# A change to a kernel

A Trainium2 kernel in raw Bass. Each change is traced through the code before it is run; then its result is given, and at the end why.

## The inputs

From the reference program:

~~~python
kernel_name = 'mk_seq_preln_d1_jaxref_r8_92be91'
_drawn_inputs = setup_inputs
def setup_inputs(seed: int=0):
    np.random.seed(seed)
    _w = jnp.asarray
    def _L0_attn_setup():
        import jax, jax.numpy as jnp
        import numpy as np
        B, L, D = (2, 256, 256)
        H, HK = (32, 8)
        HD = D // H
        W = 128
        key = jax.random.key(seed)
        ks = jax.random.split(key, 5)
        s = 1.0 / np.sqrt(D).astype(np.float32)
        return {'x': jax.random.normal(ks[0], (B, L, D), jnp.float32), 'wq': jax.random.normal(ks[1], (D, D), jnp.float32) * s, 'wk': jax.random.normal(ks[2], (D, HK * HD), jnp.float32) * s, 'wv': jax.random.normal(ks[3], (D, HK * HD), jnp.float32) * s, 'wo': jax.random.normal(ks[4], (D, D), jnp.float32) * s}
    _L0_attn_in = _L0_attn_setup()
    def _L0_ffn_setup():
        import jax, jax.numpy as jnp
        import numpy as np
        E, TOPK, H, I, NSH = (8, 2, 256, 640, 2)
        B, S = (2, 128)
        key = jax.random.key(seed)
        ks = jax.random.split(key, 8)
        sc = 0.02
        return {'x': jax.random.normal(ks[0], (B, S, H), dtype=jnp.float32), 'w_router': jax.random.normal(ks[1], (E, H), dtype=jnp.float32), 'wg': jax.random.normal(ks[2], (E, I, H), dtype=jnp.float32) * sc, 'wu': jax.random.normal(ks[3], (E, I, H), dtype=jnp.float32) * sc, 'wd': jax.random.normal(ks[4], (E, H, I), dtype=jnp.float32) * sc, 'sg': jax.random.normal(ks[5], (NSH, I, H), dtype=jnp.float32) * sc, 'su': jax.random.normal(ks[6], (NSH, I, H), dtype=jnp.float32) * sc, 'sd': jax.random.normal(ks[7], (NSH, H, I), dtype=jnp.float32) * sc}
    _L0_ffn_in = _L0_ffn_setup()
    _d = {'L0_attn_x': _L0_attn_in['x'], 'L0_attn_wq': _L0_attn_in['wq'], 'L0_attn_wk': _L0_attn_in['wk'], 'L0_attn_wv': _L0_attn_in['wv'], 'L0_attn_wo': _L0_attn_in['wo'], 'L0_ffn_w_router': _L0_ffn_in['w_router'], 'L0_ffn_wg': _L0_ffn_in['wg'], 'L0_ffn_wu': _L0_ffn_in['wu'], 'L0_ffn_wd': _L0_ffn_in['wd'], 'L0_ffn_sg': _L0_ffn_in['sg'], 'L0_ffn_su': _L0_ffn_in['su'], 'L0_ffn_sd': _L0_ffn_in['sd']}
    _x0 = _d['L0_attn_x']
    _d['L0_attn_x'] = jax.random.normal(jax.random.fold_in(jax.random.key(seed), 1), (2, 1024, 256), dtype=_x0.dtype)
    del _x0
    return _d
def setup_inputs(seed=0):
    import zlib
    import numpy as np
    out = dict(_drawn_inputs(seed))
    spreads = {}
    factors = {'L0_ffn_w_router': 3.41, 'L0_ffn_wg': 2.991, 'L0_ffn_wu': 2.963, 'L0_ffn_wd': 2.961}
    for name, (base, spread) in spreads.items():
        noise = np.random.default_rng([zlib.crc32(name.encode()), seed]).standard_normal(out[name].shape)
        drawn = base * np.exp(spread * noise) if base else spread * noise
        out[name] = jnp.asarray(drawn.astype(out[name].dtype))
    for name, factor in factors.items():
        out[name] = (out[name] * factor).astype(out[name].dtype)
    return out
~~~

## The kernel

This version passes the check below. Parts that the changes do not touch are left out, as marked.

~~~python
from contextlib import ExitStack
import numpy as np
import concourse.bass as bass
from concourse import mybir
P = 128
B, L, D = 2, 1024, 256
T = B * L
NT = T // P
H, KV, HD = 32, 8, 8
REP = H // KV
BAND = 128
E, TOPK, I, NSH = 8, 2, 640, 2
KD = D // P
KI = I // P
NC = 4
CT = T // NC
TPC = CT // P
NG = B * KV
# ... lines 19 to 24 left out
PARTS = 3
ROWS = PARTS * PARTS * HD
SHIFT_ROWS = 2
PARTNERS = (3, 2, 2)
PAIR_ROWS = HD * sum(PARTNERS)
HALF = P // 2
# ... lines 31 to 46 left out
QC, KT = L // 512, L // P
# ... lines 48 to 59 left out
def source_of(a):
    return a * KT
def below_of(a):
    return a * KT + 1
def own_of(a):
    return a * KT + 2
# ... lines 66 to 72 left out
def buffers():
    buf, turn = [], [0, 1, 2]
    for k in range(UNITS):
        if k % KT == 3 and k // KT in (1, 3):
# ... lines 77 to 89 left out
def value_order():
    order, at = [], [[] for _ in range(UNITS)]
    for a in range(QP):
        x = a * KT
        for j, units in ((x + 3, (x + 1, x + 3)), (x + 6, (x,)), (x + 7, (x + 2, x + 4)), (x + 9, (x + 5, x + 6)), (x + 11, (x + 7,))):
            order += units
            back, j = divmod(j, UNITS)
# ... lines 97 to 104 left out
VALUE_NO, VALUES_AT = value_order()
# ... lines 106 to 112 left out
def build(nc, x, wq, wk, wv, wo, wr, wexp, wsh, out):
    q_scr = nc.dram_tensor("q_scr", [PARTS, NG, HD, REP * L], BF16).ap()
    k_scr = nc.dram_tensor("k_scr", [PARTS, NG * HD, L], BF16).ap()
    shift_scr = nc.dram_tensor("shift_scr", [NG, SHIFT_ROWS, REP * KT, P], BF16).ap()
    w_scr = nc.dram_tensor("w_scr", [E * BLOCKS, P, 2, BW], F32).ap()
    o_scr = nc.dram_tensor("o_scr", [QC, NG, REP, 2 * HD, CT], F32).ap()
    xn_scr = nc.dram_tensor("xn_scr", [T + P, D], F32).ap()
    ctx = ExitStack()
    with ctx:
        def sb(name, shape, dt=F32):
            return ctx.enter_context(nc.sbuf_tensor(name, shape, dt))[tuple(slice(None) for _ in shape)]
        def sem(name):
            return ctx.enter_context(nc.semaphore(name))
        xres = sb("xres", [P, NT, D])
        ident = sb("ident", [P, P])
        stats = sb("stats", [P, TPC, 6])
        meanvar = sb("meanvar", [P, TPC, 2])
        rstd = sb("rstd", [P, TPC])
        wo_sb = sb("wo_sb", [P, KD, D])
        wr_sb = sb("wr_sb", [P, KD, E])
        logits = sb("logits", [P, NT, E])
        rt = sb("rt", [P, 10, NT, E])
        per_t = sb("per_t", [P, 8, NT])
        per_e = sb("per_e", [P, 6, E])
        token_less_T = sb("token_less_T", [P, NT])
        slot_w = sb("slot_w", [P, NTILE])
        slot_from = sb("slot_from", [P, NTILE], I32)
        slot_to = sb("slot_to", [P, NTILE], I32)
        slot_f = sb("slot_f", [P, NTILE])
        row_no = sb("row_no", [P, NTILE])
        column = sb("column", [P, P])
        now_from = sb("now_from", [P, 2], I32)
        now_to = sb("now_to", [P, 2], I32)
        tile_ef = sb("tile_ef", [P, NTILE])
        tile_slot = sb("tile_slot", [P, NTILE], I32)
        tile_need = sb("tile_need", [P, NTILE], I32)
        tile_after = sb("tile_after", [P, NTILE], I32)
        tile_first = sb("tile_first", [P, NTILE])
        adds_before = sb("adds_before", [P, NTILE])
        last_pairs = sb("last_pairs", [P, 1], I32)
        tile_end = sb("tile_end", [P, E], I32)
        steps = sb("steps", [P, NTILE])
        tile_starts = sb("tile_starts", [P, NTILE + 1])
        prio = sb("prio", [P, NT, E])
# ... lines 157 to 162 stand in the diff
        WSLOT = 2 * WEXP
        ARENA = 29952
        fence = sb("fence", [P, 2 * WSLOT + ARENA])
        start = nc.sbuf_base - 4 * (2 * WSLOT + ARENA)
        def at(name, shape, dt, word):
            return nc.alloc_sbuf_tensor_at(name, shape, dt, offset=start + 4 * word)[tuple(slice(None) for _ in shape)]
# ... lines 169 to 173 left out
        hsh = at("hsh", [P, HR, 2, CT], F32R, 2 * WSLOT + HSH)
        w_staged = wr_all[:, 1, 1:3]
        parts = at("parts", [P, 2, 3, PARTS, CT], BF16, 0)
# ... lines 177 to 182 left out
        prob = carve(RING * REP * QW).rearrange("p (c h q) -> p c h q", c=RING, h=REP)
        ring_end = top[0]
        top[0] = 0
        xn1 = carve(2 * TPC * D).rearrange("p (s t d) -> p s t d", s=2, d=D)
        x1T = carve(2 * KD * CT).rearrange("p (s k t) -> p s k t", s=2, k=KD)
        rem = carve(2 * 3 * CT).rearrange("p (s m t) -> p s m t", s=2, m=3)
        assert top[0] <= ring_end
        top[0] = 0
        gqst = carve(REP * L // 2).bitcast(BF16).rearrange("p (h q) -> p h q", h=REP)
        gkst = carve(L // 2).bitcast(BF16)
        top[0] = WSLOT
        xnc = carve(TPC * D).rearrange("p (t d) -> p t d", d=D)
        xTc = carve(KD * CT).rearrange("p (k t) -> p k t", k=KD)
# ... lines 196 to 202 left out
        pos_hot = [xres[:, TPC:3 * TPC, :].rearrange("p t d -> p (t d)").rearrange("p (t q) -> p t q", t=NT),
                   carve(NT * P).rearrange("p (t q) -> p t q", t=NT)]
        top[0] = HSH + HR * 2 * CT
        gsh = carve(2 * CT).rearrange("p (s t) -> p s t", s=2)
        hsf = carve(2 * CT).rearrange("p (s t) -> p s t", s=2)
        top[0] = ring_end
        wq_sb = carve(KD * D).rearrange("p (k n) -> p k n", k=KD)
        wk_sb = carve(KD * KV * HD).rearrange("p (k n) -> p k n", k=KD)
        wv_sb = carve(KD * KV * HD).rearrange("p (k n) -> p k n", k=KD)
        after_w = top[0]
        bandmask = carve((2 * KT - 1) * P)
        maxjunk = carve(2 * L).rearrange("p (s k) -> p s k", s=2)
        after_masks = top[0]
        top[0] = ring_end
        numer = carve(KD * CT).rearrange("p (k t) -> p k t", k=KD)
        denom = carve(KD * CT).rearrange("p (k t) -> p k t", k=KD)
# ... lines 219 to 223 left out
        vaug = carve(NG * KT * 32).rearrange("p (g t c) -> p g t c", g=NG, t=KT)
        vst = carve(2 * KT * 32).rearrange("p (s t c) -> p s t c", s=2, t=KT)
        qst = carve(2 * REP // 2 * L // 2).bitcast(BF16).rearrange("p (s h q) -> p s h q", s=2, h=REP // 2)
        kst = carve(2 * L // 2).bitcast(BF16).rearrange("p (s k) -> p s k", s=2)
        rowmax = carve(REP * KT)
        headsum = carve(2 * 32 // 2).bitcast(BF16).rearrange("p (w c) -> p w c", w=2)
        squares = carve(2 * 3 * CT // 2).bitcast(BF16).rearrange("p (s m t) -> p s m t", s=2, m=3)
        norms = carve(NC)
# ... lines 232 to 235 left out
        ones_row = carve(P)
        shift = carve(SHIFT_ROWS * P // 2).bitcast(BF16).rearrange("p (a q) -> p a q", a=SHIFT_ROWS)
        zero = carve(D)
        assert top[0] <= ARENA - QC * 512
        top[0] = ARENA - QC * 512
        osb = carve(QC * 512).rearrange("p (s q) -> p s q", s=QC)
        xsb = xres[:, 0:2, :]
# ... lines 243 to 249 left out
        ps = ctx.enter_context(nc.psum_tensor("ps", [P, 8, 512], F32))[:, :, :]
        w_in, const = sem("w_in"), sem("const")
        dve_step, pool_step = sem("dve_step"), sem("pool_step")
        a_xn, a_tp, a_xT, a_proj, a_v, a_vsb = (sem(n) for n in ("a_xn", "a_tp", "a_xT", "a_proj", "a_v", "a_vsb"))
        a_p0, a_rem, a_p1, a_p2 = (sem(n) for n in ("a_p0", "a_rem", "a_p1", "a_p2"))
        qk_stored = [sem("qk_stored0"), sem("qk_stored1")]
        shift_stored = sem("shift_stored")
        m_in, m_scores, m_free, m_t, m_shift = (sem(n) for n in ("m_in", "m_scores", "m_free", "m_t", "m_shift"))
        m_step = sem("m_step")
        st_in = [sem("st_in0"), sem("st_in1")]
        s_ready, s_free, masked, p_free, acc_free = (sem(n) for n in ("s_ready", "s_free", "masked", "p_free", "acc_free"))
        v_staged, merged, keep_ready = sem("v_staged"), sem("merged"), sem("keep_ready")
        o_stored = [sem("o_stored0"), sem("o_stored1")]
        c_in, c_oT, c_proj, c_xn, c_kept, c_tp = (sem(n) for n in ("c_in", "c_oT", "c_proj", "c_xn", "c_kept", "c_tp"))
        c_xT, c_xTc, c_lg, c_lsb = (sem(n) for n in ("c_xT", "c_xTc", "c_lg", "c_lsb"))
        r_exp, r_sel, r_rank, r_hot, r_table, r_tiles, r_index = (sem(n) for n in (
            "r_exp", "r_sel", "r_rank", "r_hot", "r_table", "r_tiles", "r_index"))
        w_raw, w_stored = [sem("w_raw0"), sem("w_raw1")], [sem("w_stored0"), sem("w_stored1")]
        w_hi, w_split, w_ready = sem("w_hi"), sem("w_split"), sem("w_ready")
        w_loaded = [sem(f"w_loaded{n}") for n in range(WSLOTS)]
        c_xlo, s_hi, s_split, e_xlo, e_hThi, r_pos, r_pos_hot, r_place = (sem(n) for n in (
            "c_xlo", "s_hi", "s_split", "e_xlo", "e_hThi", "r_pos", "r_pos_hot", "r_place"))
        s_gu, s_act, s_hid, s_down, s_out = (sem(n) for n in ("s_gu", "s_act", "s_hid", "s_down", "s_out"))
        e_in = [sem("e_in0"), sem("e_in1")]
        e_tx, e_xT, e_gu, e_act, e_hid, e_th, e_hT, e_mm, e_y = (sem(n) for n in (
            "e_tx", "e_xT", "e_gu", "e_act", "e_hid", "e_th", "e_hT", "e_mm", "e_y"))
# ... lines 276 to 281 stand in the diff
        x_in = [sem(f"x_in{c}") for c in range(NC)]
        a_sq, a_norm, u_norm, u_top, u_root, u_row, u_bias, u_flag = (sem(n) for n in (
            "a_sq", "a_norm", "u_norm", "u_top", "u_root", "u_row", "u_bias", "u_flag"))
        u_shift, u_step, a_normax = sem("u_shift"), sem("u_step"), sem("a_normax")
        band_ready = sem("band_ready")
        N_FIRST = 4
        N_CONST = 13
        A_LN = 2 * TPC + 1 + TPC - 1
        A_DVE = A_LN
        C_DVE = 4 + TPC + 2 * TPC + 1 + TPC - 1
# ... lines 292 to 295 left out
        def wait_apart(eng, what, value):
            eng.wait_ge(what, value)
            eng.sem_inc(apart, 1)
        def layernorm(eng, src, dst, base, n0, xn_done, round_):
            n = n0
            for t in range(TPC):
                nc.vector.bn_stats(stats[:, t, :], src(t)).then_inc(dve_step, 1)
                n += 1
            for t in range(TPC):
                wait_apart(eng, dve_step, base + n0 + t + 1)
                nc.vector.bn_aggr(meanvar[:, t, :], stats[:, t, :]).then_inc(dve_step, 1)
                n += 1
            eng.wait_ge(dve_step, base + n)
            nc.vector.tensor_scalar(rstd[:, :], meanvar[:, :, 1], EPS, None, ALU.add).then_inc(ln_var, 1)
            eng.wait_ge(ln_sd, round_)
            nc.vector.reciprocal(rstd[:, :], rstd[:, :]).then_inc(dve_step, 1)
            n += 1
            eng.wait_ge(dve_step, base + n)
            for t in range(TPC):
                last = nc.vector.tensor_scalar(dst(t), src(t), meanvar[:, t, 0:1], rstd[:, t:t + 1],
                                               ALU.subtract, ALU.mult)
                if t < TPC - 1:
# ... lines 318 to 321 left out
        LEAST_PAIRS = TOPK * T // P // 2
        def for_pairs(eng, ahead, body):
            pairs = eng.value_load(last_pairs[0:1, 0:1], min_val=LEAST_PAIRS - 2, max_val=NTILE // 2 - 2)
            with eng.Fori(0, LEAST_PAIRS - ahead) as i:
                body(i)
            with eng.Fori(LEAST_PAIRS - ahead, NTILE // 2 - ahead) as i:
# ... lines 328 to 348 stand in the diff
                                 q_scr[:, ds(n, 1)].rearrange("a o d x -> (o d) a x")).then_inc(m_in, 16)
                    sp.dma_start(gkst[r * 24:(r + 1) * 24, :],
                                 k_scr[r, ds(n * HD, HD), :].unsqueeze(1).to_broadcast([HD, PARTS, L])) \
# ... lines 352 to 358 stand in the diff
                            .then_inc(st_in[s], 16)
                        sp.dma_start(kst[r0:r0 + m * HD, s, :],
# ... lines 361 to 373 stand in the diff
                    sp.wait_ge(const, N_CONST)
                    for n in range(2):
                        load_stack(n, n)
# ... lines 377 to 383 stand in the diff
            sp.wait_ge(u_flag, 1)
            with sp.If(sp.value_load(flag[0:1, 0:1], min_val=0, max_val=1) > 0):
                for qc in range(QC):
                    sp.wait_ge(qk_stored[qc], B * QK_STORE + FIRST)
                with sp.Fori(0, NG) as n:
                    sp.wait_ge(m_scores, n * (REP * KT) + FIRST)
                    load_all_products(n)
                    sp.wait_ge(m_shift, n + 1 + FIRST)
                    sp.dma_start(shift_scr[ds(n, 1)].rearrange("o a r q -> r (o a) q"), shift[0:REP * KT, :, :]) \
# ... lines 393 to 407 stand in the diff
            def store_acc(n, qc):
                sp.wait_ge(acc_free, n * QC + (2 + qc + 1))
                for h in range(REP):
                    sp.dma_start(o_scr[qc, ds(n, 1), h, :, :].rearrange("o r t -> (o r) t"),
                                 osb[32 * h:32 * h + 2 * HD, qc, :]).then_inc(o_stored[qc], 16)
            def load_raw(n, blocks, first):
# ... lines 414 to 440 left out
            for qc in range(QC):
                sp.wait_ge(qk_stored[qc], B * QK_STORE + FIRST)
# ... lines 443 to 448 left out
            def load_sums(c):
                b, qc = divmod(c, QC)
                for k in range(KD):
                    for part, dst in ((0, numer), (1, denom)):
                        n0 = b * KV + k * (KV // 2)
                        sp.dma_start(dst[:, k, :], o_scr[qc, n0:n0 + KV // 2, :, part * HD:(part + 1) * HD, :]
                                     .rearrange("n h d t -> (n h) d t")).then_inc(c_in, 16)
            sp.wait_ge(o_stored[0], 16 * REP * KV + FIRST)
            load_sums(0)
            group_io(NG - 1, 1, False, False, False)
            for c in range(1, NC):
                b, qc = divmod(c, QC)
                sp.wait_ge(o_stored[qc], 16 * REP * KV * (b + 1) + FIRST)
# ... lines 462 to 464 left out
            for qc in range(QC):
                sp.wait_ge(o_stored[qc], 16 * REP * NG + FIRST)
            for p in range(2):
                sp.wait_ge(w_stored[p], 16 * SPLIT_PAIRS + FIRST)
            def load_expert(e):
# ... lines 470 to 474 left out
                sp.sem_inc(w_ready, 1)
            load_expert(0)
            def store_rows(c):
                sp.wait_ge(s_out, c * TPC + TPC + FIRST)
                sp.dma_start(out[c * CT:(c + 1) * CT, :].rearrange("(t p) d -> p t d", p=P),
                             xres[:, c * TPC:(c + 1) * TPC, :]).then_inc(row_out[c], 16)
            for c in range(NC - 1):
                store_rows(c)
            sp.wait_ge(c_lsb, NC + FIRST)
            sp.wait_ge(c_kept, 16 * NC + FIRST)
# ... lines 485 to 489 left out
            store_rows(NC - 1)
# ... lines 491 to 500 left out
        def _(pool):
            n = [0]
            def step(ins):
                n[0] += 1
                ins.then_inc(pool_step, 1)
                pool.wait_ge(pool_step, n[0])
            step(nc.gpsimd.memset(ident[:, :], 0.0))
            nc.gpsimd.affine_select(out=ident[:, :], in_=ident[:, :], compare_op=ALU.not_equal, fill=1.0, base=0,
                                    pattern=[[-1, P]], channel_multiplier=1).then_inc(ident_ready, 1)
            nc.gpsimd.memset(zero[:, :], 0.0).then_inc(zero_ready, 1)
            pool.wait_ge(zero_ready, 1)
            for p, rows in enumerate((xn_scr, out)):
                pool.dma_start(rows[T:T + P, :], zero).then_inc(e_added[p], 16)
            step(nc.gpsimd.memset(headsum[:, :, :], 1.0))
            for w, rows in enumerate((REP * HD, HD)):
                step(nc.gpsimd.affine_select(out=headsum[:, w, :], in_=headsum[:, w, :], compare_op=ALU.is_ge, fill=0.0,
                                             base=0, pattern=[[-rows, 32]], channel_multiplier=1))
# ... lines 518 to 527 stand in the diff
                                    pattern=[[1, P]], channel_multiplier=-1).then_inc(const, 1)
            nc.gpsimd.memset(onesb[:, :], 1.0).then_inc(const, 1)
            nc.gpsimd.iota(steps[:, :], [[1, NTILE]], base=0, channel_multiplier=0,
                           allow_small_or_imprecise_dtypes=True).then_inc(const, 1)
            nc.gpsimd.memset(tile_first[:, :], 1.0).then_inc(const, 1)
            nc.gpsimd.iota(adds_before[:, :].rearrange("p (i a) -> p i a", a=2), [[16, NTILE // 2], [16, 2]], base=0,
                           channel_multiplier=0, allow_small_or_imprecise_dtypes=True).then_inc(const, 1)
            nc.gpsimd.iota(row_no[:, :], [[0, NTILE]], base=0, channel_multiplier=1,
                           allow_small_or_imprecise_dtypes=True).then_inc(const, 1)
            nc.gpsimd.iota(column[:, :], [[1, P]], base=0, channel_multiplier=0,
                           allow_small_or_imprecise_dtypes=True).then_inc(const, 1)
            nc.gpsimd.iota(token_less_T[:, :], [[P, NT]], base=-T, channel_multiplier=1,
                           allow_small_or_imprecise_dtypes=True).then_inc(const, 1)
            nc.gpsimd.iota(tile_starts[:, :], [[P, NTILE + 1]], base=0, channel_multiplier=0,
                           allow_small_or_imprecise_dtypes=True).then_inc(const, 1)
            for p in range(2):
# ... lines 544 to 549 stand in the diff
                                         base=(KT - 1) * P, pattern=[[-1, wide]], channel_multiplier=1))
            nc.gpsimd.affine_select(out=bandmask[:, :], in_=bandmask[:, :], compare_op=ALU.is_ge, fill=0.0,
                                    base=BAND - (KT - 1) * P, pattern=[[1, wide]], channel_multiplier=-1) \
                .then_inc(band_ready, 1)
            for keep, own in ((keep_own, True), (keep_below, False)):
                step(nc.gpsimd.memset(keep[:, :], 1.0))
                nc.gpsimd.affine_select(out=keep[:, :], in_=keep[:, :], compare_op=ALU.is_ge if own else ALU.is_gt, fill=0.0,
                                        base=0, pattern=[[-1 if own else 1, P]], channel_multiplier=1 if own else -1) \
                    .then_inc(keep_ready, 1)
            def keep_part(dst, src, own):
                nc.gpsimd.affine_select(
                    out=dst, in_=src, compare_op=ALU.is_ge if own else ALU.is_gt, fill=0.0, base=0,
                    pattern=[[0, REP], [-1 if own else 1, P]], channel_multiplier=1 if own else -1).then_inc(masked, 1)
# ... lines 563 to 595 left out
            def add(j, i, p, n):
# ... lines 597 to 605 left out
                pool.sem_inc(y_free, 1)
            pool.wait_ge(c_kept, 16 * NC + FIRST)
# ... lines 608 to 615 left out
            for c in range(NC):
# ... lines 617 to 627 left out
        def _(act):
            act.sem_inc(s_free, BUFS)
# ... lines 630 to 632 left out
            def xT1_out(c):
                act.wait_ge(a_tp, c + 1)
                for k in range(KD):
                    nc.scalar.copy(x1T[:, c % 2, k, :], ps[:, k, :]).then_inc(a_xT, 1)
            def first_parts(c):
                qc = c % QC
                act.wait_ge(qk_stored[qc], c // QC * QK_STORE + FIRST)
                for m in range(3):
                    r = P if m < 2 else KV * HD
                    act.wait_ge(a_proj, c * 3 + m + 1)
                    nc.scalar.copy(parts[0:r, qc, m, 0, :], ps[0:r, 2 + m, :]).then_inc(a_p0, 1)
                    act.wait_ge(a_p0, c * 3 + m + 1)
# ... lines 645 to 650 stand in the diff
            xT1_out(0)
            root(2)
            for c in range(NC):
                first_parts(c)
                if c + 1 < NC:
# ... lines 656 to 663 stand in the diff
                    back, v = tenant_before(k, SLOT)
                    act.wait_ge(p_free, n * UNITS + (UNITS * (1 - back) + VALUE_NO[v] + 1))
                    act.wait_ge(s_ready, n * UNITS + (k + 1))
                    if k in MERGE_NO:
                        act.wait_ge(merged, n * NMERGE + (MERGE_NO[k] + 1))
                    score = ps[:, 2 * BUF[k]:2 * BUF[k] + 2, :]
                    if k == source_of(0):
                        nc.scalar.activation(prob[:, SLOT[k], :, 0:P],
                                             score.rearrange("p b (h q) -> p (b h) q", q=QW)[:, :, 0:P], ACT.Exp,
                                             scale=SCALE).then_inc(s_free, 1)
                    else:
                        nc.scalar.activation(prob[:, SLOT[k], :, :].rearrange("p h q -> p (h q)"),
                                             score.rearrange("p b x -> p (b x)"), ACT.Exp, scale=SCALE).then_inc(s_free, 1)
            def x2_out(c):
                act.wait_ge(c_tp, c + 1)
                for k in range(KD):
                    nc.scalar.copy(x2T[:, 0, k, ds(c * CT, CT)], ps[:, 6 + k, :]).then_inc(c_xT, 1)
                act.dma_start(xn_scr[ds(c * CT, CT), :].rearrange("(t p) d -> p t d", p=P), xnc).then_inc(c_kept, 16)
            STEPS = NSH * KI
            def shared(c, more):
                for q in range(STEPS):
# ... lines 685 to 688 left out
                    nc.scalar.copy(hsh[:, q % HR, 0, :], hsf[:, q % 2, :]).then_inc(s_hi, 1)
                    if more and q == 4:
                        root(c + (NC + 2))
                    if more and q == 7:
                        x2_out(c + 1)
            root(NC + 1)
            x2_out(0)
            with act.Fori(0, NC - 1) as c:
                shared(c, True)
            act.wait_ge(c_lsb, NC + FIRST)
            nc.scalar.activation(rt[:, 0, :, :], logits[:, :, :], ACT.Exp, scale=-1.0).then_inc(r_exp, 1)
            shared(NC - 1, False)
            def xT_out(j, p):
                act.wait_ge(e_tx, j + 1)
                nc.scalar.copy(xsT[:, p, 0], ps[:, 7, 0:D].rearrange("p (k t) -> p k t", k=KD)).then_inc(e_xT, 1)
            def hT_out(j, p):
                act.wait_ge(e_th, j + 1)
                nc.scalar.copy(hidT[:, p, 0].rearrange("p k t -> p (k t)"),
# ... lines 707 to 723 left out
            gate(j + 1, 1)
            hT_out(j + 1, 1)
        @block.vector
        def _(dve):
            dve.sem_inc(m_free, 2)
            dve.sem_inc(a_p1, 3)
# ... lines 730 to 737 stand in the diff
                for m in range(3):
                    r = P if m < 2 else KV * HD
                    dve.wait_ge(a_p0, c * 3 + m + 1)
                    nc.vector.tensor_tensor(rem[0:r, qc, m, :], ps[0:r, 2 + m, :], parts[0:r, qc, m, 0, :],
                                            ALU.subtract).then_inc(a_rem, 1)
                    dve.wait_ge(a_p1, c * 3 + (m + 1 + 3))
                    nc.vector.tensor_tensor(parts[0:r, qc, m, 2, :], rem[0:r, qc, m, :], parts[0:r, qc, m, 1, :],
                                            ALU.subtract).then_inc(a_p2, 1)
                dve.wait_ge(a_v, c + 1)
                nc.vector.tensor_copy(vaug[:, b * KV:(b + 1) * KV, qc * TPC:(qc + 1) * TPC, 0:HD],
                                      ps[:, 5, 0:TPC * KV * HD].rearrange("p (t g d) -> p g t d", t=TPC, g=KV)) \
# ... lines 749 to 753 left out
            dve.wait_ge(first_const, N_FIRST)
            for c in range(NC):
                last_parts(c)
                if c + 2 < NC:
                    norm1(c + 2)
            dve.wait_ge(a_p2, NC * 3)
            dve.wait_ge(a_normax, NC + FIRST)
            dve.wait_ge(const, N_CONST)
# ... lines 762 to 769 left out
            nc.vector.tensor_scalar(norm_row[0:1, 2:3], norm_row[0:1, 2:3], SCALE * SCALE * ROUNDING, 1e30,
                                    ALU.mult, ALU.min).then_inc(u_top, 1)
            dve.wait_ge(u_root, 1)
            nc.vector.tensor_scalar(norm_row[0:1, 4:5], norm_row[0:1, 3:4], BOUNDED, None, ALU.is_le).then_inc(u_step, 1)
            dve.wait_ge(u_step, 3)
            nc.vector.tensor_scalar(flag[0:1, :], norm_row[0:1, 4:5], -1.0, 1.0, ALU.mult, ALU.add).then_inc(u_flag, 1)
# ... lines 776 to 781 stand in the diff
            with dve.If(dve.value_load(flag[0:1, 0:1], min_val=0, max_val=1) > 0):
                dve.wait_ge(band_ready, 1)
                with dve.Fori(0, NG) as g:
                    for q in range(REP * KT):
                        wait_apart(dve, m_scores, g * (REP * KT) + (q + 1) + FIRST)
                        w0 = (KT - 1 - q % KT) * P
                        nc.vector.tensor_tensor_reduce(
                            out=maxjunk[:, q % 2, :], in0=ps[:, 2 * (q % 2):2 * (q % 2) + 2, :].rearrange("p b n -> p (b n)"),
                            in1=bandmask[:, w0:w0 + L], scale=1.0, scalar=-3.0e38, op0=ALU.add, op1=ALU.max,
# ... lines 791 to 793 left out
                    nc.vector.tensor_scalar(shift[0:REP * KT, 0, :], ps[0:REP * KT, 7, 0:P], -1.0, None, ALU.mult) \
                        .then_inc(m_step, 1)
                    dve.wait_ge(m_step, g + 1)
                    nc.vector.scalar_tensor_tensor(out=shift[0:REP * KT, 1, :], in0=ps[0:REP * KT, 7, 0:P], scalar=-1.0,
                                                   in1=shift[0:REP * KT, 0, :], op0=ALU.mult, op1=ALU.subtract) \
                        .then_inc(m_shift, 1)
            def stage_values(g, s):
                nc.vector.tensor_copy(vst[:, s, :, :], vaug[:, ds(g, 1), :, :].rearrange("p o t c -> p (o t) c")) \
                    .then_inc(v_staged, 1)
            def acc_out(g, qc):
                dve.wait_ge(p_free, g * UNITS + (UNITS + (qc + 1) * (UNITS // QC)))
                dve.wait_ge(o_stored[qc], g * (16 * REP) + FIRST)
                nc.vector.tensor_copy(osb[:, qc, :], ps[:, 6 + qc, :]).then_inc(acc_free, 1)
# ... lines 807 to 809 left out
            def merge_left(g, a):
                wait_apart(dve, s_ready, g * UNITS + (below_of(a) + 1))
                nc.vector.copy_predicated(half_of(below_of(a), False),
                                          keep_own[:, :].bitcast(I32).unsqueeze(1).to_broadcast([P, REP, P]),
                                          half_of(source_of(a), False)).then_inc(merged, 1)
            def merge_right(g, a):
# ... lines 816 to 818 left out
                nc.vector.copy_predicated(half_of(own_of(a), True),
                                          keep_below[:, :].bitcast(I32).unsqueeze(1).to_broadcast([P, REP, P]),
# ... lines 821 to 832 left out
            def shared_place(n, p):
                j, block = divmod(n * 2 + p - E * BLOCKS, BLOCKS)
# ... lines 835 to 855 left out
            def x_rows(c, t):
                return xres[:, ds(c * TPC + t, 1), :].rearrange("p o d -> p (o d)")
            first_base = base
            INVERT = 4
            def invert(c, i):
                if i == 0:
                    dve.wait_ge(c_in, c * 64 + 64)
                n = CT // INVERT
# ... lines 864 to 867 left out
            def new_rows(c):
                n = INVERT
                for t in range(TPC):
# ... lines 871 to 876 left out
                n = layernorm(dve, lambda t: x_rows(c, t), lambda t: xnc[:, t, :], c * C_DVE + first_base, n, c_xn,
                              c + (NC + 1))
# ... lines 879 to 1005 left out
            def tiles():
                link(nc.vector.tensor_tensor(cmp, ends.unsqueeze(1).to_broadcast([P, NTILE, E]),
                                             steps[:, :].unsqueeze(2).to_broadcast([P, NTILE, E]), ALU.is_le))
# ... lines 1009 to 1025 left out
            def slot_rows(k):
                slot, w, tile_no, hot = (slot0, slot1)[k], (w1, w2)[k], wsum, tile_hot[k]
                over_tiles = lambda v, n: v.unsqueeze(2).to_broadcast([P, NT, n])
                link(nc.vector.tensor_tensor(from_tile, over_tiles(slot, NTILE + 1),
                                             tile_starts[:, :].unsqueeze(1).to_broadcast([P, NT, NTILE + 1]), ALU.is_ge))
# ... lines 1031 to 1036 left out
            def place_rows(k):
# ... lines 1038 to 1040 left out
                else:
                    dve.wait_ge(c_kept, 16 * NC + FIRST)
                dve.wait_ge(r_pos, k + 1)
                nc.vector.tensor_tensor(pos_hot[k], column[:, :].unsqueeze(1).to_broadcast([P, NT, P]),
                                        (slot0, slot1)[k].unsqueeze(2).to_broadcast([P, NT, P]), ALU.is_equal) \
# ... lines 1046 to 1058 left out
            shared(NC - 1, False, (select_second, weigh, count_rows, count_tiles_and_place,
# ... lines 1060 to 1095 left out
            y_out(j + 1, 1)
        @block.tensor
        def _(pe):
            def transpose_x(c):
                pe.wait_ge(a_xn, c + 1)
                for k in range(KD):
                    for t in range(TPC):
# ... lines 1103 to 1109 stand in the diff
            for c in range(NC):
                pe.wait_ge(a_xT, c * KD + KD)
                for m in range(3):
                    w = wq_sb[:, :, m * P:(m + 1) * P] if m < 2 else wk_sb
                    r = P if m < 2 else KV * HD
                    pe.wait_ge(a_p1, c * 3 + (m + 1))
                    for k in range(KD):
# ... lines 1117 to 1130 stand in the diff
                    last = nc.tensor.matmul(ps[32 * m:32 * m + 32, 6, :], headsum[:, m // 2, :],
                                            squares[:, c % QC, m, :], start=True, stop=True)
                last.then_inc(a_norm, 1)
            pe.wait_ge(u_norm, 1)
            nc.tensor.transpose(ps[0:1, 7, 0:96], norm[0:96, :], ident[0:96, 0:96]).then_inc(u_row, 1)
            pe.wait_ge(u_flag, 2)
            pe.wait_ge(const, N_CONST)
            nc.tensor.matmul(ps[:, 7, 128:129], ones_row[0:1, :], norm_row[0:1, 5:6], start=True, stop=True) \
                .then_inc(u_shift, 1)
            pe.wait_ge(u_bias, 1)
            pe.wait_ge(a_p2, NC * 3)
            with pe.If(pe.value_load(flag[0:1, 0:1], min_val=0, max_val=1) > 0):
                with pe.Fori(0, NG) as n:
                    pe.wait_ge(m_in, n * STACK_IN + STACK_IN)
                    for h in range(REP):
                        for qt in range(KT):
                            q = h * KT + qt
                            pe.wait_ge(m_free, n * (REP * KT) + (q + 1))
                            for half in range(2):
                                last = nc.tensor.matmul(ps[:, 2 * (q % 2) + half, :], gqst[0:ROWS, h, qt * P:(qt + 1) * P],
                                                        gkst[0:ROWS, half * 512:(half + 1) * 512], start=True, stop=True)
                            last.then_inc(m_scores, 1)
                    pe.wait_ge(m_free, n * (REP * KT) + (REP * KT + 2))
                    pe.wait_ge(m_shift, n + FIRST)
                    nc.tensor.transpose(ps[0:REP * KT, 7, 0:P], rowmax[:, :], ident[:, :]).then_inc(m_t, 1)
                pe.wait_ge(m_shift, NG + FIRST)
            def scores(n, s, turn, k):
                if k == 0:
                    pe.wait_ge(st_in[s], turn * PAIR_IN + PAIR_IN)
# ... lines 1160 to 1166 left out
                for half in range(2):
                    r0 = half * HALF
                    last = nc.tensor.matmul(ps[:, 2 * BUF[k] + half, :], kst[r0:r0 + HALF, s, kt * P:(kt + 1) * P],
                                            qst[r0:r0 + HALF, s, :, a * QW:(a + 1) * QW], start=True, stop=True)
                last.then_inc(s_ready, 1)
            def values(n, s, k):
                a, kt = UNIT[k]
                qc, no = a // 2, VALUE_NO[k]
# ... lines 1175 to 1180 left out
                if no % (UNITS // QC) == 0:
                    pe.wait_ge(acc_free, n * QC + (qc + 1))
                for h in range(REP):
                    last = nc.tensor.matmul(ps[32 * h:32 * h + 32, 6 + qc, a % 2 * QW:(a % 2 + 1) * QW], vst[:, s, kt, :],
                                            prob[:, SLOT[k], h, :], start=(no % KT == 0), stop=(no % KT == KT - 1))
# ... lines 1186 to 1197 left out
            SPILL = 1 + max(j for j in range(UNITS) if any(back for back, _ in VALUES_AT[j]))
            def group(n, s, turn):
                for j in range(SPILL, UNITS):
                    turn_of(n, s, turn, j, True, True)
                for j in range(SPILL):
                    turn_of(n + 1, 1 - s, turn + s, j, True, True)
            for k in range(LAG):
                scores(0, 0, 0, k)
            for j in range(SPILL):
                turn_of(0, 0, 0, j, False, True)
            with pe.Fori(0, NG // 2 - 1) as it:
                group(it * 2, 0, it)
                group(it * 2 + 1, 1, it)
            group(NG - 2, 0, NG // 2 - 1)
            for j in range(SPILL, UNITS):
                turn_of(NG - 1, 1, NG // 2 - 1, j, True, False)
            for j in range(SPILL):
                for back, k in VALUES_AT[j]:
                    if back:
                        values(NG - 1, 1, k)
            pe.wait_ge(acc_free, 2 + NG * QC)
            def project(c):
                pe.wait_ge(c_oT, c + 1)
                pe.wait_ge(c_lsb, c + FIRST)
                for t in range(TPC):
# ... lines 1223 to 1228 left out
            def transpose_rows(c):
                pe.wait_ge(c_xn, c + 1)
                for k in range(KD):
                    for t in range(TPC):
                        last = nc.tensor.transpose(ps[:, 6 + k, t * P:(t + 1) * P], xnc[:, t, k * P:(k + 1) * P],
                                                   ident[:, :])
                last.then_inc(c_tp, 1)
            def router(c):
                pe.wait_ge(c_xTc, c + 1)
                for t in range(TPC):
# ... lines 1239 to 1258 left out
            def shared_up(c, q):
                pe.wait_ge(s_hid, c * STEPS + max(q - 1, 0) + FIRST)
                for half in range(2):
                    o = half * I + (q % KI) * P
                    for k in range(KD):
                        for w, v in PRODUCTS:
                            last = nc.tensor.matmul(ps[:, 2 * (q % 2) + half, :], wr_all[:, q // KI, k, w, o:o + P],
                                                    x2T[:, v, k, ds(c * CT, CT)], start=(k == 0 and w + v == 0),
                                                    stop=(k == KD - 1 and (w, v) == PRODUCTS[-1]))
                last.then_inc(s_gu, 1)
            def shared_down(c, q):
                if q == 0:
                    pe.wait_ge(s_out, c * TPC + FIRST)
                pe.wait_ge(s_split, c * STEPS + (q + 1))
                o = (q % KI) * D
                for t in range(TPC):
# ... lines 1275 to 1303 left out
            with pe.Fori(0, NC - 1) as c:
                shared(c, True)
            shared(NC - 1, False)
            pe.wait_ge(r_tiles, 5)
            def routed_xT(j, p, half):
                pe.wait_ge(e_in[p], half * 16 + 16)
# ... lines 1310 to 1362 left out
            def pair_of_tiles(i):
# ... lines 1364 to 1368 left out
                _, slot_3 = routed_rest(j + 1, 1, lambda: slot_2, i + 1, lambda: slot_tile(j + 3))
                routed_down(j + 1, 1, slot_1)
                routed_up_first(j + 3, 1, slot_3)
            pe.wait_ge(s_out, NC * TPC + FIRST)
# ... lines 1373 to 1404 left out
~~~

## The check

Each version is built for the chip and then run in the instruction-level simulator with its race detector on. The run must end, and the outputs must be finite and agree with the reference within bounds. A version can fail by a data race, a semaphore race, a deadlock, NaN or inf, wrong values, a read of memory that it has not written, or a refusal by the build. The simulator fills memory that was never written with NaN and refuses most reads of bytes that still belong to an earlier tile.

## Change 1, to the kernel above

~~~diff
--- before.py
+++ after.py
@@ -157,6 +157,7 @@
         selb = sb("selb", [P, NT, E], BF16)
         before = sb("before", [P, P], BF16)
         onesb = sb("onesb", [P, P], BF16)
+        exp_of_one = sb("exp_of_one", [P, 1])
         keep_own = sb("keep_own", [P, P])
         keep_below = sb("keep_below", [P, P])
         WEXP = BLOCKS * BW
@@ -276,6 +277,7 @@
         row_out = [sem(f"row_out{c}") for c in range(NC)]
         e_added = [sem("e_added0"), sem("e_added1")]
         y_free, now_ix = sem("y_free"), sem("now_ix")
+        shift_rows = sem("shift_rows")
         apart = sem("apart")
         ln_var, ln_sd = sem("ln_var"), sem("ln_sd")
         first_const, zero_ready, ident_ready = sem("first_const"), sem("zero_ready"), sem("ident_ready")
@@ -328,21 +330,31 @@
                 with eng.If(pairs > i + (ahead - 2)):
                     body(i)
             return pairs
+        q_rows = q_scr.rearrange("a n d (h l) -> a (n d h) l", l=L)
+        def store_parts(eng, c):
+            b, qc = divmod(c, QC)
+            for m in range(3):
+                eng.wait_ge(a_p2, c * 3 + m + 1)
+                r0, r = (b * (H * HD) + m * P, P) if m < 2 else (b * (KV * HD), KV * HD)
+                rows = (q_rows if m < 2 else k_scr)[:, r0:r0 + r, qc * CT:(qc + 1) * CT]
+                eng.dma_start(rows.rearrange("a r t -> r a t"), parts[0:r, qc, m, :, :]).then_inc(qk_stored[qc], 16)
         @block.sync
         def _(sp):
+            def load_rows(eng, t0, t1, c):
+                eng.dma_start(xres[:, t0:t1, :], x[t0 * P:t1 * P, :].rearrange("(t p) d -> p t d", p=P)) \
+                    .then_inc(x_in[c], 16)
+            load_rows(sp, 0, TPC // 2, 0)
             for one in (*qk_stored, m_scores, shift_stored, *o_stored, c_proj, c_kept, m_shift, s_hid, s_out, e_xT,
                         e_hid, e_hT, e_y, e_xlo, e_mm, *w_stored, a_vsb, a_normax, c_lsb):
                 sp.sem_inc(one, FIRST)
             sp.sem_inc(w_split, 2)
-            for c in range(NC):
-                sp.dma_start(xres[:, c * TPC:(c + 1) * TPC, :],
-                             x[c * CT:(c + 1) * CT, :].rearrange("(t p) d -> p t d", p=P)).then_inc(x_in[c], 16)
+            for c in range(1, NC):
+                load_rows(sp, c * TPC, (c + 1) * TPC, c)
             sp.wait_ge(zero_ready, 1)
             for n in range(2):
                 sp.dma_start(shift_scr[n * 8:(n + 1) * 8].rearrange("n a r q -> (n a r) q")
                              .rearrange("(p x) q -> p (x q)", p=P),
                              zero.bitcast(BF16)[:, 0:512]).then_inc(shift_stored, 16)
-            q_rows = q_scr.rearrange("a n d (h l) -> a (n d h) l", l=L)
             def load_all_products(n):
                 for r in range(PARTS):
                     sp.dma_start(gqst[r * 24:(r + 1) * 24, :, :],
@@ -352,7 +364,7 @@
                         .then_inc(m_in, 16)
             def load_stack(n, s):
                 for half in range(2):
-                    x0, r0 = half * (REP // 2 * L), half * HALF
+                    x0, r0 = half * (REP // 2 * L), half * HALF + SHIFT_ROWS
                     for r, m in enumerate(PARTNERS):
                         sp.dma_start(qst[r0:r0 + m * HD, s, :, :],
                                      q_scr[0:m, ds(n, 1), :, x0:x0 + REP // 2 * L].rearrange("a o d x -> (o d) a x")) \
@@ -361,13 +373,8 @@
                                      k_scr[r, ds(n * HD, HD), :].unsqueeze(1).to_broadcast([HD, m, L])) \
                             .then_inc(st_in[s], 16)
                         r0 += m * HD
-            for c in range(NC):
-                b, qc = divmod(c, QC)
-                for m in range(3):
-                    sp.wait_ge(a_p2, c * 3 + m + 1)
-                    r0, r = (b * (H * HD) + m * P, P) if m < 2 else (b * (KV * HD), KV * HD)
-                    rows = (q_rows if m < 2 else k_scr)[:, r0:r0 + r, qc * CT:(qc + 1) * CT]
-                    sp.dma_start(rows.rearrange("a r t -> r a t"), parts[0:r, qc, m, :, :]).then_inc(qk_stored[qc], 16)
+            for c in range(NC - 1):
+                store_parts(sp, c)
                 if c == QC - 1:
                     for n in range(QC):
                         sp.wait_ge(qk_stored[n], QK_STORE + FIRST)
@@ -377,7 +384,7 @@
             sp.wait_ge(shift_stored, 32 + FIRST)
             def load_shift(n, s):
                 for half in range(2):
-                    r0, n0 = half * HALF + PAIR_ROWS, half * (REP // 2 * KT)
+                    r0, n0 = half * HALF, half * (REP // 2 * KT)
                     sp.dma_start(qst[r0:r0 + SHIFT_ROWS, s, :, :],
                                  shift_scr[ds(n, 1), :, n0:n0 + REP // 2 * KT, :]
                                  .rearrange("o a (h t) q -> (o a) h (t q)", h=REP // 2)).then_inc(st_in[s], 16)
@@ -393,15 +400,17 @@
                         .then_inc(shift_stored, 16)
                 sp.wait_ge(shift_stored, 32 + 16 * NG + FIRST)
                 sp.wait_ge(m_scores, NG * REP * KT + FIRST)
+                sp.wait_ge(shift_rows, 4)
                 load_shift(0, 0)
                 load_shift(1, 1)
             with sp.Else():
+                for s in range(2):
+                    sp.wait_ge(shift_rows, 2 * s + 2)
+                    sp.sem_inc(st_in[s], 32)
                 sp.wait_ge(u_bias, 1)
                 sp.dma_start(shift_scr[:, 0].rearrange("n r q -> n (r q)").rearrange("n (y x) -> n y x", x=512),
                              shift_fill).then_inc(shift_stored, 16)
                 sp.wait_ge(shift_stored, 48 + FIRST)
-                load_shift(0, 0)
-                load_shift(1, 1)
             def load_pair(n, s):
                 load_stack(n, s)
                 load_shift(n, s)
@@ -518,10 +527,6 @@
                 nc.gpsimd.affine_select(out=headsum[:, w, :], in_=headsum[:, w, :], compare_op=ALU.is_ge, fill=0.0,
                                         base=rows - 1, pattern=[[rows, 32]], channel_multiplier=-1) \
                     .then_inc(first_const, 1)
-            step(nc.gpsimd.memset(vaug[:, :, :, :], 0.0))
-            nc.gpsimd.memset(vaug[:, :, :, HD:2 * HD], 1.0).then_inc(first_const, 1)
-            nc.gpsimd.memset(qst[:, :, :, :].bitcast(F32), 0.0).then_inc(const, 1)
-            nc.gpsimd.memset(kst[:, :, :], 1.0).then_inc(const, 1)
             nc.gpsimd.memset(ones_row[:, :], 1.0).then_inc(const, 1)
             step(nc.gpsimd.memset(before[:, :], 1.0))
             nc.gpsimd.affine_select(out=before[:, :], in_=before[:, :], compare_op=ALU.is_gt, fill=0.0, base=0,
@@ -544,6 +549,9 @@
                 pool.wait_ge(e_added[p], 16)
             nc.gpsimd.iota(prio[:, :, :], [[0, NT], [-1, E]], base=E, channel_multiplier=0,
                            allow_small_or_imprecise_dtypes=True).then_inc(const, 1)
+            pool.wait_ge(a_xn, 2)
+            step(nc.gpsimd.memset(vaug[:, :, :, :], 0.0))
+            nc.gpsimd.memset(vaug[:, :, :, HD:2 * HD], 1.0).then_inc(first_const, 1)
             wide = (2 * KT - 1) * P
             step(nc.gpsimd.memset(bandmask[:, :], MASKED))
             step(nc.gpsimd.affine_select(out=bandmask[:, :], in_=bandmask[:, :], compare_op=ALU.is_gt, fill=0.0,
@@ -645,6 +653,8 @@
                     nc.scalar.activation(squares[0:r, qc, m, :], parts[0:r, qc, m, 0, :], ACT.Square).then_inc(a_sq, 1)
                     act.wait_ge(a_rem, c * 3 + m + 1)
                     nc.scalar.copy(parts[0:r, qc, m, 1, :], rem[0:r, qc, m, :]).then_inc(a_p1, 1)
+            act.dma_start(xres[:, TPC // 2:TPC, :], x[TPC // 2 * P:TPC * P, :].rearrange("(t p) d -> p t d", p=P)) \
+                .then_inc(x_in[0], 16)
             for dst, w in ((wq_sb, wq), (wk_sb, wk), (wv_sb, wv), (wo_sb, wo), (wr_sb, wr)):
                 act.dma_start(dst, w.rearrange("(k p) n -> p k n", p=P)).then_inc(w_in, 16)
             root(1)
@@ -656,8 +666,15 @@
                     xT1_out(c + 1)
                 if c + 2 < NC:
                     root(c + 3)
+            store_parts(act, NC - 1)
             act.wait_ge(u_top, 1)
             nc.scalar.activation(norm_row[0:1, 3:4], norm_row[0:1, 2:3], ACT.Sqrt).then_inc(u_root, 1)
+            act.wait_ge(const, N_CONST)
+            nc.scalar.activation(exp_of_one[0:1, :], ones_row[0:1, 0:1], ACT.Exp)
+            act.wait_ge(u_shift, 1)
+            for s in range(2):
+                nc.scalar.copy(qst[HALF:HALF + 1, s, :, :].rearrange("p h q -> p (h q)"),
+                               ps[HALF:HALF + 1, 7, 128:129].to_broadcast([1, REP // 2 * L])).then_inc(shift_rows, 1)
             act.sem_inc(p_free, UNITS)
             for n in range(NG):
                 for k in EXP_NO:
@@ -730,8 +747,10 @@
             dve.sem_inc(acc_free, 2)
             dve.sem_inc(y_free, 1)
             nc.vector.memset(squares[KV * HD:P, :, 2, :], 0.0).then_inc(first_const, 1)
+            nc.vector.memset(qst[:, :, :, :].bitcast(F32), 0.0).then_inc(const, 1)
+            nc.vector.memset(kst[:, :, :], 1.0).then_inc(const, 1)
             def norm1(c):
-                dve.wait_ge(x_in[c], 16)
+                dve.wait_ge(x_in[c], 16 if c else 32)
                 layernorm(dve, lambda t: xres[:, c * TPC + t, :], lambda t: xn1[:, c % 2, t, :], c * A_LN, 0, a_xn, c + 1)
             def last_parts(c):
                 b, qc = divmod(c, QC)
@@ -776,6 +795,9 @@
             nc.vector.scalar_tensor_tensor(out=norm_row[0:1, 5:6], in0=norm_row[0:1, 3:4], scalar=-1.0 / SCALE,
                                            in1=norm_row[0:1, 4:5], op0=ALU.mult, op1=ALU.mult).then_inc(u_flag, 1)
             dve.wait_ge(u_shift, 1)
+            for s in range(2):
+                nc.vector.tensor_copy(qst[0:1, s, :, :].rearrange("p h q -> p (h q)"),
+                                      ps[0:1, 7, 128:129].to_broadcast([1, REP // 2 * L])).then_inc(shift_rows, 1)
             nc.vector.tensor_copy(shift_fill, ps[:, 7, 128:129].to_broadcast([P, 512])).then_inc(u_bias, 1)
             base = NC * A_DVE
             dve.wait_ge(u_flag, 2)
@@ -1103,7 +1125,11 @@
                         last = nc.tensor.transpose(ps[:, k, t * P:(t + 1) * P], xn1[:, c % 2, t, k * P:(k + 1) * P],
                                                    ident[:, :])
                 last.then_inc(a_tp, 1)
+            def idle_turns(bank, n):
+                for _ in range(n):
+                    nc.tensor.transpose(ps[:, bank, 0:P], ident[:, :], ident[:, :])
             pe.wait_ge(ident_ready, 1)
+            idle_turns(7, 24)
             transpose_x(0)
             pe.wait_ge(first_const, N_FIRST)
             pe.wait_ge(w_in, 16 * 5)
@@ -1117,14 +1143,14 @@
                         last = nc.tensor.matmul(ps[0:r, 2 + m, :], w[:, k, :], x1T[:, c % 2, k, :],
                                                 start=(k == 0), stop=(k == KD - 1))
                     last.then_inc(a_proj, 1)
+                if c + 1 < NC:
+                    transpose_x(c + 1)
                 pe.wait_ge(a_vsb, c + FIRST)
                 for t in range(TPC):
                     for k in range(KD):
                         last = nc.tensor.matmul(ps[:, 5, t * 64:(t + 1) * 64], x1T[:, c % 2, k, t * P:(t + 1) * P],
                                                 wv_sb[:, k, :], start=(k == 0), stop=(k == KD - 1))
                 last.then_inc(a_v, 1)
-                if c + 1 < NC:
-                    transpose_x(c + 1)
                 pe.wait_ge(a_normax, c + FIRST)
                 pe.wait_ge(a_sq, c * 3 + 3)
                 for m in range(3):
~~~

### Trace

1. The hunks, in order.
- New SBUF tile `exp_of_one` [P,1], 4 bytes per partition.
- New semaphore `shift_rows`.
- `store_parts(eng, c)` is hoisted out of sync, and `q_rows` with it. `x` chunk 0 is split: sync loads tiles 0-1, the ACT queue loads tiles 2-3, both on `x_in[0]`.
- `load_stack` rows move to `half*HALF + SHIFT_ROWS`, and `load_shift` rows to `half*HALF`.
- Sync stores chunks 0..2 of `parts`; ACT stores chunk 3.
- In the flag branch sync waits `shift_rows` 4. In Else it waits 2 then 4, does `sem_inc(st_in[s], 32)`, and drops two `load_shift` calls.
- The `qst` and `kst` memsets move from gpsimd to vector; the `vaug` memsets move later on gpsimd, after `a_xn` 2.
- ACT gains `exp_of_one` and two copies into `qst` row 64; vector gains two copies into `qst` row 0.
- PE gains 24 idle transposes into bank 7, and `transpose_x(c + 1)` moves before the value matmuls.

2. Row layout of `qst`/`kst`. PAIR_ROWS = 8*7 = 56. Before, pairs sat in rows 0-55 and shift rows in 56-57. After, shift rows are 0-1 (64-65) and pairs 2-57 (66-121). `kst` is memset to 1.0 everywhere, and `load_stack` writes its 56 rows at the same shifted `r0`, so `kst` rows 0-1 and 64-65 stay 1.0. Rows 58-63 of `qst` stay 0 against 1.0. The contraction is unchanged. The move puts the shift row at start partitions 0 and 64, legal for an engine write.

3. Shift in the Else path. `shift_fill` is broadcast from `ps[:, 7, 128:129]` and written to `shift_scr[:, 0]`; row 1 there is zero. For the first two groups, `qst` row 0 gets the same value by vector and row 64 by ACT; rows 1 and 65 keep the memset zero. Does the later load go to the same values? `shift_fill` goes to row 0 only, rows 1 stay zero from `zero`. Values agree, both rounded to BF16 from the same PSUM word.

4. `st_in` accounting. One pair adds stack loads 2 halves * 3 partners * 2 DMAs * 16 = 192, plus shift 2*16 = 32. In Else `sem_inc(st_in[s], 32)` replaces those 32, so `PAIR_IN` is still met. Is the 32 ordered after the row writes? Sync waits `shift_rows` 2s+2. Increments come from two engines: vector does s=0 and s=1, ACT does s=0 and s=1. Value 2 can be met by vector's s=0 and s=1 alone, before ACT has written row 64 of s=0; equally by ACT's two. Then `st_in[0]` gains 32 without row 64 written for s=0. This is a wait which different increments can meet.

5. Does something else order ACT's copy before PE's first `scores(0, 0, 0, k)`? PE waits `u_bias` 1, which vector sets after its two row copies. ACT's copies follow `act.wait_ge(u_shift, 1)`; each copies 1024 or more columns on one partition. `QW` is not printed, but `L` is 1024 and the copy has REP//2*L = 2048 elements. Nothing printed has PE wait on an ACT increment after that, before `scores`: `s_free` is preset by `act.sem_inc(s_free, BUFS)` at ACT's very start, in its first line. So for `scores(0, ...)` the only order with ACT's first copy is through `st_in[0]`, hence through `shift_rows` ≥ 2. For s=1, value 4 needs all four increments, so that one closes.

6. Can the race arise in time? Vector's two copies: 2048 elements each from PSUM, about (120 + 2048)/0.96, roughly 2.3 µs each, total about 4.5 µs. ACT's: (172 + 2048)/1.2, about 1.85 µs each. If both begin on `u_shift`, ACT's first ends at 1.85, vector's first at 2.3, so 2 is met by one of each; ACT's second at 3.7. But ACT may be late or early: the order is not fixed, and a detector that follows semaphore order rather than time does not accept it. ACT first waits `const`, loads the Exp table on `exp_of_one`, then `u_shift`; `u_shift` is behind `u_flag` 2 on PE. ACT is also behind `store_parts(act, NC-1)`, though `u_top` follows that too.

7. PSUM bank 7 at the same time. Vector reads `ps[0:1, 7, 128:129]`, then `shift_fill` reads `ps[:, 7, 128:129]` over all 128 partitions, including quadrant 2; ACT reads `ps[64:65, 7, 128:129]` in quadrant 2. Nothing orders the two reads: both wait only `u_shift`. The Trainium skill's PSUM page says that two different engines on one bank and quadrant at once raise `PSUM_COLLISION`, reads against reads included. On the estimate, ACT's copies span 0-3.7 µs and vector's `shift_fill` read starts at about 4.5 µs, so overlap in time is close rather than sure; vector's row copies lie in quadrant 0, apart from ACT's quadrant 2. In semaphore order, though, the pair is unordered on every schedule. Whether the simulator's detector flags two reads of one bank is not stated by the code. Next, PE's later write into bank 7: in the Else path the accumulator `ps[.., 6 + qc]` with qc=1 is bank 7, first written after an `s_ready` and `s_free` chain running through ACT's Exp, which issues after ACT's copies, so that write is after ACT's read. In the flag branch, transpose into bank 7 waits `m_free`/`m_shift`, no ACT step: `ps[0:32, 7, 0:P]` lies in quadrant 0, apart from ACT's partition 64.

8. Other memory. `exp_of_one[0:1]` reads `ones_row`, covered by `const` N_CONST. The count stays 13, since the two moved memsets still add to `const`. `first_const` still totals 4: squares, two headsum, vaug. Does waiting `a_xn` 2 on gpsimd deadlock? PE waits `first_const` 4 after `transpose_x(0)`, and vector waits it before `last_parts(0)`. `a_xn` 2 comes from `norm1(1)`, before that vector wait if both early norms precede it; those lines are left out, but `norm1(c + 2)` in the loop implies `norm1(0)` and `norm1(1)` came earlier. Do norms need PE? `ln_sd` comes from ACT `root(1)`, `root(2)`; ACT does `root(1)`, `xT1_out(0)`, `root(2)`, needing `a_tp` 1, before the `first_const` wait. No cycle.

9. PE reordering. `transpose_x(c+1)` writes banks 0-1 after chunk c's projections. ACT's copy of `x1T` for c came before `a_xT`, which PE waited. `xT1_out(c+1)` writes slot (c+1)%2, whose last reader is the value matmul of c-1. `a_tp` c+2 now precedes `a_v` c+1 but follows `a_v` c in PE order, and completion is in order. This closes. Idle transposes write bank 7 with `ident` as both operands, after `ident_ready`; bank 7 next has PE writes only, later read via `u_row`.

10. Chunk 3 stores by ACT: `a_p2` waits 10..12 come from vector's `last_parts(3)`, which needs `a_p1` from ACT's `first_parts(3)`, already issued. The sync engine's `qk_stored` waits still total. `x_in[0]` 32 takes both DMAs; no intermediate wait.

11. Weighing. First in issue order is the `shift_rows` counter: `sp.wait_ge(shift_rows, 2 * s + 2)` at 2 can be met by vector+vector, ACT+ACT or one of each, which leaves row 64 or row 0 of `qst` slot 0 unordered with the first `scores` reads. This is certain as an ordering fault on every schedule. The unordered bank 7 reads stand second, and depend on time. The forecast is a semaphore race, with a data race on `qst` or bank 7 as the alternative report.

Verdict before the run: it fails with a semaphore race (chance of passing: 13 in 100).

### Result

The version failed with a data race.

~~~text
PsumBankConflict: PSUM bank conflict (core 0): Activation READ(ps) and the earlier DVE READ(ps) both use PSUM bank 7, partitions 64-95, and nothing orders them: the earlier instruction is DVE instruction #102 and engine Activation is only synchronized with DVE instructions through #99.
Prior Instruction I-3517 : DVE TensorCopy out=[dt.bfloat16@arena_50_set+52632:[[59904, 128], [1, 512]]] in=[dt.float32@ps_set+3712:[[4096, 128], [0, 512]]]  update:S[u_bias]++1
Current Instruction I-1554 : ACT TensorCopy wait:S[u_shift]>=1 out=[dt.bfloat16@arena_50_set+3877120:[[59904, 1], [1, 2048]]] in=[dt.float32@ps_set+265856:[[4096, 1], [0, 2048]]]  update:S[shift_rows]++1
~~~

## Trying a fix

Step 7 found it: DVE's `shift_fill` copy (I-3517) and ACT's `shift_rows` copy (I-1554) read bank 7, partitions 64-95, unordered. ACT must wait for `u_bias`. Step 4's counter also needs mending: DVE's two increments then come first, so slot `s` needs `s + 3`.

~~~diff
--- before.py
+++ after.py
@@ -406,5 +406,5 @@
             with sp.Else():
                 for s in range(2):
-                    sp.wait_ge(shift_rows, 2 * s + 2)
+                    sp.wait_ge(shift_rows, s + 3)
                     sp.sem_inc(st_in[s], 32)
                 sp.wait_ge(u_bias, 1)
@@ -672,5 +672,5 @@
             act.wait_ge(const, N_CONST)
             nc.scalar.activation(exp_of_one[0:1, :], ones_row[0:1, 0:1], ACT.Exp)
-            act.wait_ge(u_shift, 1)
+            act.wait_ge(u_bias, 1)
             for s in range(2):
                 nc.scalar.copy(qst[HALF:HALF + 1, s, :, :].rearrange("p h q -> p (h q)"),
~~~

`u_bias` follows DVE's three reads, so both ACT copies read bank 7 after them. Increments of `shift_rows` now come in one order, two by DVE and then two by ACT, so counts 3 and 4 name ACT's first and second copy. No cycle appears, since DVE reaches `u_bias` without a later ACT step. The remaining risk is a second fault in the moved stores or memsets that the first report hid. Chance of passing: 85 in 100.

The patched version passed the check.

The run confirms that the two edits together pass; neither was run alone, and the patched version was not run on a chip. The patch cures the bank 7 fault by ordering ACT's two reads after vector's `shift_fill` read. It gives up the overlap of ACT's copies with vector's own row copies, which lie in another quadrant and, for the bank, needed no order. The counts `s + 3` rely on that order. That `PAIR_IN` is 224, so that PE's first `scores` needs the 32 that sync adds to `st_in[0]`, rests on a line that is left out.

## Why change 1 failed

The deciding rule is from the Trainium skill's PSUM page: two engines on one bank and 32-partition quadrant at once collide, read against read included. The kernel before the change had the `shift_fill` read, but the printed ACT reads of bank 7 came only later, from `x2_out` on.

A chip is exposed too: an overlap raises `PSUM_COLLISION` and mostly returns wrong data to the readers. Whether these two overlap on a given run is a matter of timing, and was not tried on a chip.

The trace in hindsight. Step 7 found the exact pair and cited the read-against-read rule. It then said that the detector's view of two reads "is not stated", and step 11 ranked the pair second because it "depend[s] on time". The rule counts two reads as a collision, and step 7 had called the pair unordered "on every schedule"; those two facts made it as certain an ordering fault as the counter's, whatever the estimated durations.

Step 7's timing also started ACT's copies at `u_shift`, although step 6 had noted the Exp table load before them. The Trainium skill's ScalarE page gives roughly 2.66 µs for a switch of table set, which could push ACT's copies into vector's `shift_fill`.

Step 4's `shift_rows` fault stands in the failing code, but it was not what the run reported. Step 11 stretched it too far in saying that row 0 of `qst` could also be left unordered: as step 5 had said, PE waits `u_bias`, which vector raises after both of its row copies, so only ACT's row 64 is exposed. Step 3's "same PSUM word" is wrong as well: each partition holds its own word, and the `ones_row` matmul gives them all one value.

To carry over. When a change gives a second engine a read or a write in a PSUM bank, compare it by bank and 32-partition quadrant with every other engine's access, reads included, and rank an unordered pair as a fault without weighing estimated durations.
